# A change to a kernel

A Trainium2 kernel in Tile. Each change is traced through the code before it is run; then its result is given, and at the end why.

## The inputs

From the reference program:

~~~python
kernel_name = 'mk_xattn_ffn_d1_seqx_r4_fa3e8d'
~~~

The reference program's inputs, by name, type and shape:

~~~text
x: float32 [8, 256, 512]
fside_S2_0: float32 [256]
ctx_2048: float32 [8, 256, 512]
L0_xattn_k: float32 [32, 512]
L0_ffn_gate_w: float32 [8, 512]
L0_ffn_shared_wg: float32 [704, 512]
L0_ffn_shared_wu: float32 [704, 512]
L0_ffn_shared_wd: float32 [512, 704]
L0_ffn_exp_wg: float32 [8, 352, 512]
L0_ffn_exp_wu: float32 [8, 352, 512]
L0_ffn_exp_wd: float32 [8, 512, 352]
~~~

## The kernel

This version passes the check below. Parts that the changes do not touch are left out, as marked.

~~~python
from contextlib import ExitStack
import concourse.bass as bass
import concourse.tile as tile
from concourse import mybir
from concourse.masks import make_identity
from concourse._compat import with_exitstack
F32 = mybir.dt.float32
I32 = mybir.dt.int32
AF = mybir.ActivationFunctionType
ALU = mybir.AluOpType
AX = mybir.AxisListType
PE = mybir.EngineType.PE
P = 128
B, D, L = 8, 256, 512
NH = 8
H = D // NH
NT = 16
R = D // NT
NTOK = NT * P
NLB = L // P
NCHUNK = 4
TPC = NT // NCHUNK
TC = TPC * P
NEXP = 8
FF = 352
F_TILES = [(0, 128), (128, 128), (256, 96)]
SFF = 2 * FF
NSF = 6
LAST = SFF % P
HT = TC // 2
NGU = 2 * NLB * FF
NWD = len(F_TILES) * L
Q = 32
NQ = P // Q
HALVES = 2 * NTOK // P
CPE = NTOK // P
SQUARES = (7, 8, 9, 11, 12, 13, 14)
NFIX = 2
NPURE, NPAIR, NFOUR, NCOND = 25, 4, 4, 32
NFIXED = NFIX * NEXP
NDYN = NPURE - NFIXED
FIXED_ENDS = 2 + 2 * NFIX
NMIX = NPAIR + NFOUR
NSURE, NHALF = NPURE + NMIX, NMIX + NCOND
NBLK = NPURE + NHALF
OWN = [e for n in range(2) for e in range(n, NEXP, 2)]
OWN_ROWS = [P - Q if e % 2 else P // 2 for e in range(NEXP)]
SURE_ENDS = 2 * NDYN + NPAIR
FOURS = 1000
HP = P // 2
SIN, SOUT = (0, 0, 1, 1), (0, 1, 1, 0)
BIN, BOUT = (1, 3, 0, 2), (0, 2, 1, 3)
STRAIGHT, TURNED = (6, 7, 4, 5, 3, 2, 5, 4), (2, 3)
TZ = [(d, d - 1) for d in STRAIGHT] + [(d - 1, d) for d in TURNED] + [(1, 0), (0, 1)]
NTZ = len(TZ) * HP
TZ_AT = {(0, 3): 0, (1, 3): 2, (0, 1): 4, (1, 2): 4, (0, 2): 6, (2, 3): 8}
TZ_10, TZ_01 = 10, 11
H9 = 10
EPS = 1e-5
CTXBUFS, TZBUFS = 4, 3
WARM, FILL = 5, 1
LATE = 2
SCALE = 2.5
# ... lines 64 to 78 left out
):
    nc = tc.nc
    V, G, A, T, S = nc.vector, nc.gpsimd, nc.scalar, nc.tensor, nc.sync
    ctx.enter_context(tc.manual_schedule())
    PS = bass.MemoryType.PSUM
    def pool(name, bufs=1, stack=ctx, **kw):
        return stack.enter_context(tc.tile_pool(name=name, bufs=bufs, **kw))
# ... lines 86 to 97 left out
    def load_tile(t):
        if t < NT:
            x1[t] = cvp.tile([P, L], F32, tag="x1", name=f"x1_{t}")
            S.dma_start(out=x1[t], in_=xv[t])
            ctxT[t] = cvp.tile([P, NLB + 2, B, R], F32, tag="ctx", name=f"ctxT_{t}", bufs=CTXBUFS)
            S.dma_start(out=ctxT[t], in_=cT[t])
    def load_residual(t):
        if 0 <= t < NT:
            x2[t] = shp.tile([P, L], F32, tag="x2", name=f"x2_{t}", bufs=9)
            S.dma_start(out=x2[t], in_=x[t])
    def load_toeplitz(h):
        if h < H:
            tzs[h] = cvp.tile([P, NTZ], F32, tag="tz", name=f"tz_{h}", bufs=TZBUFS)
            S.dma_start(out=tzs[h], in_=toep[h])
# ... lines 112 to 115 left out
    ones = const.tile([P, P], F32, name="ones")
    G.memset(ones, 1.0)
    A.activation(const.tile([P, 1], F32, name="table_first"), ones[:, :1], AF.Sqrt)
    filler = rows.tile([P, 2 * P], F32, tag="xg", name="filler")
    G.memset(filler, 0.0)
    ident = kept.tile([P, P], F32, name="ident")
    make_identity(nc, ident)
    skip_sb = const.tile([P, D], F32, name="skip_sb")
    S.dma_start(out=skip_sb, in_=skip.partition_broadcast(P))
    gw_sb = const.tile([P, NLB, 32], F32, name="gw_sb")
    G.memset(gw_sb, 0.0)
    S.dma_start(out=gw_sb[:, :, :NEXP], in_=gwT.rearrange("(k p) e -> p k e", p=P))
    load_tile(2)
    rank = const.tile([P, NEXP], F32, name="rank")
    base = const.tile([P, NEXP], F32, name="base")
# ... lines 131 to 133 left out
    upper = const.tile([P, P], F32, name="upper")
# ... lines 135 to 144 left out
    def iota(name, n, step, mult, base=0, dtype=F32):
        t = const.tile([P, n], dtype, name=name)
        G.iota(
            t,
            pattern=[[step, n]],
            base=base,
            channel_multiplier=mult,
            allow_small_or_imprecise_dtypes=True,
        )
        return t
    tokoff = iota("tokoff", NT, P, 1, base=-NTOK)
    lane = iota("lane", 1, 0, 1)
    place = const.tile([P, NEXP], F32, name="place")
    G.tensor_copy(place, base)
    xn_d = dram.tile([NTOK + 2 * P, L], F32, name="xn_d")
    xv_d = [dram.tile([P, L], F32, name=f"xv_d{t}") for t in range(NT)]
    cv_d = {t: dram.tile([P, L], F32, name=f"cv_d{t}") for t in SQUARES}
    NCOL = NEXP * CPE
    table = dram.tile([P * NCOL, 2], F32, name="table")
    zero = rows.tile([P, L], F32, tag="xg", name="zero")
    G.memset(zero, 0.0)
    S.dma_start(out=table.rearrange("(p c) f -> p (c f)", p=P), in_=zero[:, : 2 * NCOL])
    for at in (slice(NTOK, NTOK + P), slice(NTOK + P, NTOK + 2 * P)):
        S.dma_start(out=xn_d[at, :], in_=zero)
        S.dma_start(out=out[at, :], in_=zero)
    entries = const.tile([P, NCHUNK, TPC, 2, 2], F32, name="entries")
    masks = []
    for n in range(2):
# ... lines 173 to 175 left out
        masks.append(const.tile([P, 2 * TPC + 1, NEXP], F32, name=f"mask{n}"))
        G.memset(masks[n], 0.0)
    wshd = held.tile([P, NSF, L], F32, name="wshd")
    wT = cvp.tile([P, NLB, 2, HT], F32, tag="wT", name="wT", bufs=1)
    wst_d = [dram.tile([P, 14 * P], F32, name=f"wst_d{ft}") for ft in range(NSF - 1)]
    raw, ups = {}, {}
    def raw_load(ft):
        if ft < 2:
            ups[ft] = shp.tile([P, 14, P], F32, tag="wst", name=f"wst_0_{ft}", bufs=2)
            raw[ft] = ups[ft].rearrange("p n m -> p (n m)")
        else:
            own, tag, n = (held, "hT", NSF * TC) if ft % 2 == 0 else (shp, "tb", 4 * TC)
            raw[ft] = own.tile([P, n], F32, tag=tag, name=f"raw_{ft}")[:, : 14 * P]
        S.dma_start(out=raw[ft][:, : 8 * P], in_=sgu[:, ft * 8 * P : (ft + 1) * 8 * P])
    def raw_sums(ft):
        def q(n):
            return raw[ft][:, n * 2 * P : (n + 1) * 2 * P]
        G.tensor_tensor(q(4), q(2), q(3), ALU.add)
        G.tensor_tensor(q(2), q(0), q(2), ALU.subtract)
        G.tensor_tensor(q(5), q(4), q(0), ALU.subtract)
        G.tensor_tensor(q(6), q(1), q(5), ALU.subtract)
    def raw_store(ft):
        S.dma_start(out=wst_d[ft], in_=raw.pop(ft))
    def load_up(n):
        c, ft = divmod(n, NSF)
        last = c == NCHUNK - 1
        if last and ft == 3:
            w = []
            for b0 in range(0, 14, NLB):
                part = rows.tile([P, NLB, P], F32, tag="xg", name=f"wst_{c}_{ft}_{b0}")
# ... lines 206 to 213 left out
        if last and ft == 2:
            flat = shp.tile([P, NLB * TC], F32, tag="xfT", name=f"wst_{c}_{ft}", bufs=2)
            w = flat[:, : 14 * P].rearrange("p (n m) -> p n m", m=P)
        elif last and ft == NSF - 1:
            flat = shp.tile([P, L], F32, tag="x2", name=f"wst_{c}_{ft}", bufs=9)
            w = flat.rearrange("p (n m) -> p n m", m=P)
        else:
            w = shp.tile([P, 14, P], F32, tag="wst", name=f"wst_{c}_{ft}", bufs=2)
# ... lines 222 to 227 left out
    def load_shared():
        S.dma_start(
            out=wshd[:, : NSF - 1], in_=sd[: (NSF - 1) * P].rearrange("(t p) d -> p t d", p=P)
        )
        for half in range(2):
            S.dma_start(
                out=wshd[half * LAST : (half + 1) * LAST, NSF - 1], in_=sd[(NSF - 1) * P :]
            )
    def shared_sums(parts, wT=wT):
        b11, b12 = [wshd[:, 0:2, n : n + HT] for n in (0, HT)]
        b21, b22 = [wshd[:, 2:4, n : n + HT] for n in (0, HT)]
        t1, t2, t3, t4 = [wT[:, n] for n in range(NLB)]
        if 0 in parts:
            G.tensor_tensor(t1, b12, b11, ALU.subtract)
            G.tensor_tensor(t2, b22, t1, ALU.subtract)
        if 1 in parts:
            G.tensor_tensor(t4, b21, t2, ALU.subtract)
            G.tensor_tensor(t3, b22, b12, ALU.subtract)
    def stats(mv, n, src):
        st = small.tile([P, V.BN_STATS_DIM], F32, tag="st", name=f"st{n}")
        V.bn_stats(st, src)
        V.bn_aggr(mv, st)
    eps = const.tile([P, 1], F32, name="eps")
    G.memset(eps, EPS)
    def root(n, var, scale):
        r = small.tile([P, 1], F32, tag="rstd", name=f"rstd{n}", bufs=3)
        A.activation(r, var, AF.Sqrt, scale=scale, bias=eps)
        return r
    def sums_of(src, scratch, n):
        mean = small.tile([P, 1], F32, tag="mean", name=f"mean{n}")
        var = small.tile([P, 1], F32, tag="var", name=f"var{n}")
        A.activation(scratch, src, AF.Identity, accum_out=mean)
        A.mul(mean, mean, -1.0 / L)
        A.activation(scratch, src, AF.Square, bias=mean, accum_out=var)
        return mean, var
    def bias(n, mean, r, sign):
        nb = small.tile([P, 1], F32, tag="nb", name=f"nb{n}", bufs=3)
        V.tensor_scalar(nb, mean, r, sign, ALU.mult, ALU.mult)
        return nb
    def rstd_of(mv, n):
        r = root(n, mv[:, 1:2], 1.0)
        V.reciprocal(r, r)
        nb = small.tile([P, 1], F32, tag="nb", name=f"nb{n}", bufs=3)
        V.scalar_tensor_tensor(nb, mv[:, 0:1], -1.0, r, ALU.mult, ALU.mult)
        return r, nb
    def normed(xn, src, rb):
        A.activation(xn, src, AF.Identity, scale=rb[0], bias=rb[1])
    def transposed(dst, src, n):
        pt = ps_tp.tile([P, NLB, P], F32, tag="tp", name=f"pt{n}")
        for k in range(NLB):
            T.transpose(pt[:, k, :], src[:, k * P : (k + 1) * P], ident)
        A.copy(dst, pt)
    vT, convT, xfT, xn1, xn2 = {}, {}, {}, {}, {}
    def make_first_vT():
        vT[0] = cvp.tile([P, NLB, B, R], F32, tag="vT", name="vT_0", bufs=2)
        xn = xn1.pop(0)
        own = ps_tp.tile([P, NLB, P], F32, tag="tp", name="ptv_own")
        pt = ps_tp.tile([P, NLB, P], F32, tag="tp", name="ptv_0")
# ... lines 286 to 289 left out
        kvs[0] = cvp.tile([P, NLB, B, NH, NH], F32, tag="kv", name="kv_0")
# ... lines 291 to 294 left out
    def make_vT(t):
        vT[t] = cvp.tile([P, NLB, B, R], F32, tag="vT", name=f"vT_{t}", bufs=2)
        transposed(vT[t].rearrange("p k b r -> p k (b r)"), xn1.pop(t), f"v_{t}")
    xq = {}
    def quarters(key, rows_d):
        own, tag = (rows, "xT") if key == ("f", NT - 2) else (cvp, "xq")
        xq[key] = own.tile([P, NQ, P], F32, tag=tag, name=f"xq_{key[0]}{key[1]}", bufs=3)
        for q in range(NQ):
            S.dma_start(
                out=xq[key][q * Q : (q + 1) * Q],
                in_=rows_d[:, q * P : (q + 1) * P].rearrange("(c b) m -> b c m", b=Q),
            )
    def squares_T(dst, key):
        V.transpose(
            dst.rearrange("p k (c b) -> p c k b", b=Q),
            xq.pop(key).rearrange("p c (k a) -> p c k a", a=Q),
        )
    ahead = {}
    def first_sums(t):
        if t >= NT:
            return
        xn1[t] = cvp.tile([P, NQ, NLB, Q], F32, tag="xn1", name=f"xn1_{t}", bufs=2)
        ahead[t] = sums_of(x1[t], xn1[t].rearrange("p s k a -> p (s k a)"), f"1_{t}")
    def first_root(t):
        mean, var = ahead[t]
        ahead[t] = mean, root(f"1_{t}", var, 1.0 / L)
    def first_bias(t):
        mean, r = ahead.pop(t)
        V.reciprocal(r, r)
        rb = r, bias(f"1_{t}", mean, r, 1.0)
        ahead[t] = rb
    def first_norm(t):
        rb = ahead.pop(t)
        xn = xn1.pop(t)
        normed(xn, x1.pop(t).rearrange("p (k s a) -> p s k a", s=NQ, a=Q), rb)
        A.dma_start(out=xv_d[t], in_=xn.rearrange("p s k a -> p (s k a)"))
    def square_vT(t):
        vT[t] = cvp.tile([P, NLB, B, R], F32, tag="vT", name=f"vT_{t}", bufs=2)
        squares_T(vT[t].rearrange("p k b r -> p k (b r)"), ("v", t))
    def second_norm(t, rb):
        own, tag, n = (rows, "xg", 4) if t == NT - 1 else (cvp, "xn2", 2)
        xn = own.tile([P, L], F32, tag=tag, name=f"xn2_{t}", bufs=n)
        normed(xn, x2[t], rb)
        if t < NT - 1:
            A.dma_start(out=xn_d[t * P : (t + 1) * P, :], in_=xn)
            return
        xn2[t] = rows.tile([P, NLB, NQ, Q], F32, tag="xg", name="xn2_kqa")
        A.copy(xn2[t], xn.rearrange("p (q k a) -> p k q a", q=NQ, a=Q))
        S.dma_start(out=xn_d[t * P : (t + 1) * P, :], in_=xn)
    def xfT_of(t):
        c, i = divmod(t, TPC)
        if i == 0:
            xfT[c] = shp.tile([P, NLB, TPC, P], F32, tag="xfT", name=f"xfT_{c}", bufs=2)
        return xfT[c][:, :, i, :]
    def square_xfT(t):
        squares_T(xfT_of(t), ("f", t))
    def make_xfT(t):
        transposed(xfT_of(t), xn2.pop(t).rearrange("p k q a -> p (k q a)"), f"f_{t}")
    kvs, kss, boths = {}, {}, {}
    def head_cols(h):
        t, hh = divmod(h, 2)
        return t, slice(hh * NH, (hh + 1) * NH)
    def multiply(engine, h, at, v):
        t, cols = head_cols(h)
        engine.tensor_tensor(
            kvs[h][:, at],
            v[:, :, cols].unsqueeze(2).to_broadcast([P, B, NH, NH]),
            ctxT[t][:, at, :, cols].unsqueeze(3).to_broadcast([P, B, NH, NH]),
            ALU.mult,
        )
    def make_kv(h):
        if h >= H:
            return
        if h > 0:
            kvs[h] = cvp.tile([P, NLB, B, NH, NH], F32, tag="kv", name=f"kv_{h}")
# ... lines 370 to 372 left out
        if h >= H9:
            ks = rows.tile([P, L], F32, tag="xg", name=f"ks_{h}")
            flat = kv.rearrange("p k b j i -> p k (b j i)")
            G.tensor_tensor(ks, flat[:, BIN.index(0)], flat[:, BIN.index(1)], ALU.add)
            td = cvp.tile([P, 2, P], F32, tag="td", name=f"td_{h}", bufs=2)
# ... lines 378 to 380 left out
    def conv_products(h, between=None):
        kv, tz = kvs.pop(h).rearrange("p k b j i -> p k (b j i)"), tzs.pop(h)
        nine = h >= H9
        if nine:
            ks, td = kss.pop(h)
            same = ps_tp.tile([P, L], F32, tag="tp", name=f"same_{h}")
        pss = {
            n: ps_acc.tile([P, 2, B, NH, NH], F32, tag="acc", name=f"cv_{h}_{n}")
# ... lines 389 to 396 left out
        left = [list(n) for n in total]
        def product(lb, w, x, cols=whole):
            here = [n for n in range(2) if cols.start <= n * HP < cols.stop]
            first = left[lb][here[0]] == total[lb][here[0]]
            for n in here:
                left[lb][n] -= 1
            return T.matmul(
                banks[lb][cols],
                lhsT=w,
                rhs=x,
                start=first,
                stop=all(left[lb][n] == 0 for n in here),
            )
        def of(at, n=2, rows=whole):
            return tz[rows, at * HP : (at + n) * HP]
        def diagonal():
            def corner(lb, same_in, same_out):
                n = SIN[lb] if same_in else 1 - SIN[lb]
                at = TZ_01 if (n == 0) == (same_in == same_out) else TZ_10
                cols = half[SOUT[lb] if same_out else 1 - SOUT[lb]]
                return product(lb, of(at, 1, half[n]), kv[half[n], BIN.index(lb)], cols)
# ... lines 418 to 421 left out
            tc.add_manual_dep(
# ... lines 423 to 433 left out
        else:
            order = [(0, 1), (2, 3)]
            T.matmul(same, lhsT=of(TZ_AT[0, 2]), rhs=ks, start=True, stop=True)
            again, turned = [
                rows.tile([P, L], F32, tag="xg", name=f"{name}_{h}") for name in ("same", "turned")
# ... lines 439 to 456 left out
    def weigh(h, n, ps):
        t, cols = head_cols(h)
        if t not in convT:
            own, tag = (rows, "picked") if t == NT - 1 else (cvp, "conv")
            convT[t] = own.tile([P, NLB, B, R], F32, tag=tag, name=f"convT_{t}", bufs=2)
# ... lines 462 to 465 left out
        prod = cvp.tile([P, 2 * B, NH, NH], F32, tag="prod", name=f"prod_{h}_{n}", bufs=1)
# ... lines 467 to 480 left out
    BY_HEAD = "p k b (h i) -> p (k b h) i"
    def skip_products(h):
# ... lines 483 to 485 left out
        if t not in skips:
            own, tag, n = (rows, "picked", 2) if t == NT - 1 else (cvp, "skip", 2)
            skips[t] = own.tile([P, NLB, B, R], F32, tag=tag, name=f"skip_{t}", bufs=n)
# ... lines 489 to 494 left out
    def skip_sum(t):
        if t >= NT:
            return
        n = 2 * B * 2
        sums[t] = small.tile([P, 3 * n], F32, tag="w", name=f"w_{t}")
        V.tensor_reduce(
            sums[t][:, : 2 * n], skips[t].rearrange(BY_HEAD, i=NH), AX.X, ALU.add
        )
    def skip_turn(t):
        if t >= NT:
            return
        n = 2 * B * 2
        for half in range(2):
            A.copy(
                sums[t][half * HP : (half + 1) * HP, 2 * n :],
                sums[t][(1 - half) * HP : (2 - half) * HP, :n],
            )
    def skip_spread(t):
        if t >= NT:
            return
        G.tensor_tensor(
            skips[t].rearrange(BY_HEAD, i=NH),
            ctxT[t][:, 2:].rearrange(BY_HEAD, i=NH),
            sums.pop(t)[:, 2 * B * 2 :].unsqueeze(2).to_broadcast([P, NLB * B * 2, NH]),
            ALU.mult,
        )
    def add_skip(t):
        V.tensor_tensor(convT[t], convT[t], skips.pop(t), ALU.add)
    res = {}
    def residual_T(t):
        pt = ps_tp.tile([P, NLB, P], F32, tag="tp", name=f"ptr_{t}")
        for k in range(NLB):
            T.transpose(pt[:, k, :], convT[t][:, k].rearrange("p b r -> p (b r)"), ident)
        res[t] = pt
    def residual_squares(t):
        rt = rows.tile([P, NQ, NLB, Q], F32, tag="xT", name=f"rt_{t}", bufs=3)
# ... lines 531 to 534 left out
        S.dma_start(out=cv_d[t], in_=rt.rearrange("p j k a -> p (j k a)"))
        rd = rows.tile([P, NQ, NLB, Q], F32, tag="xT", name=f"rd_{t}", bufs=3)
# ... lines 537 to 542 left out
    def add_residual(t):
        if t not in SQUARES:
            add_residual_T(t)
            return
        V.tensor_tensor(x2[t], x2[t], res.pop(t), ALU.add)
    def add_residual_T(t):
        ps = res.pop(t).rearrange("p k (i a) -> p k i a", a=Q)
        v = x2[t].rearrange("p (i k a) -> p k i a", i=NQ, a=Q)
        V.tensor_tensor(v, v, ps, ALU.add)
    lg, plT, picks = {}, {}, {}
    scatters = []
    def route_logits(c):
        pl = ps_tp.tile([P, TC], F32, tag="tp", name=f"pl_{c}")
        for k in range(NLB):
            T.matmul(
                pl[32 * k : 32 * (k + 1)],
                lhsT=gw_sb[:, k, :],
                rhs=xfT[c][:, k].rearrange("p i t -> p (i t)"),
                start=True,
                stop=True,
            )
        lg[c] = small.tile([P, TC], F32, tag="lg", name=f"lg_{c}")
        A.copy(lg[c], pl)
    def route_T(c):
        plT[c] = ps_tp.tile([P, TPC, P], F32, tag="tp", name=f"plT_{c}")
        for i in range(TPC):
            T.transpose(plT[c][:, i, :], lg[c][:, i * P : (i + 1) * P], ident)
    shape = [P, TPC, NEXP]
    def along(t):
        return t.unsqueeze(2).to_broadcast(shape)
    def route_scores(c, between=None):
        logit = small.tile(shape, F32, tag="logit", name=f"logit_{c}")
        V.tensor_reduce(
            logit,
            plT[c].rearrange("p i (k e) -> p i e k", k=NLB)[:, :, :NEXP, :],
            AX.X,
            ALU.add,
        )
        if between:
            between()
        A.activation(plT[c][:, :, :NEXP], logit, AF.Sigmoid)
    def route_pick(c):
        def rt(name, s=shape, dtype=F32):
            return small.tile(s, dtype, tag=name, name=f"{name}_{c}")
        ps = plT.pop(c)
        def pt(n, m=NEXP):
            return ps[:, :, 32 * n : 32 * n + m]
        score, left, key = pt(0), pt(1), pt(2)
        best = rt("best", [P, TPC])
        top, sel = [], []
        for n in range(2):
            src = left if n else score
            top.append(rt(f"top{n}", [P, TPC]))
            sel.append(rt(f"sel{n}"))
# ... lines 597 to 601 left out
            if n == 0:
                V.scalar_tensor_tensor(left, sel[0], -2.0, score, ALU.mult, ALU.add)
        second, den = pt(3, 1)[:, :, 0], ps[:, :, 3 * 32 + 1]
        V.tensor_reduce(second, left, AX.X, ALU.max)
        V.tensor_tensor(den, top[0], second, ALU.add)
        V.tensor_scalar(den, den, 1e-20, 1.0 / SCALE, ALU.add, ALU.mult)
# ... lines 608 to 616 left out
    def route_ranks(c):
        _, _, mask = picks[c]
        ps = ps_tp.tile([P, TPC + 1, NEXP], F32, tag="tp", name=f"rk_{c}")
        for n in range(TPC + 1):
            T.matmul(
                ps.rearrange("p i e -> p (i e)"),
                lhsT=ones if n else upper,
                rhs=mask[:, TPC - n : 2 * TPC + 1 - n].rearrange("p i e -> p (i e)"),
                start=(n == 0),
                stop=(n == TPC),
            )
        ranks[c] = ps
    def route_places(c):
        def rt(name, s=shape, dtype=F32):
            return small.tile(s, dtype, tag=name, name=f"{name}_{c}")
        sel, entry, _ = picks.pop(c)
        ps = ranks.pop(c)
# ... lines 634 to 640 left out
        for n in range(2):
            at, to = rt("at"), rt(f"to{n}", [P, TPC], I32)
            V.tensor_tensor(at, pos, sel[n], ALU.mult)
            with nc.allow_low_precision(reason="whole numbers below 2**14"):
                V.tensor_reduce(to, at, AX.X, ALU.add)
            for i in range(TPC):
                ins = G.indirect_dma_start(
                    out=table,
                    out_offset=bass.IndirectOffsetOnAxis(ap=to[:, i : i + 1], axis=0),
                    in_=entry[:, i, n, :],
                    in_offset=None,
                    bounds_check=P * NCOL - 1,
                    oob_is_err=True,
                )
                tc.declare_no_dep(ins.ins, group="table", reason="no two rows have one place")
                tc.add_to_no_dep_group("table", ins.ins)
                scatters.append(ins)
    hTs, tbs = {}, {}
    owed = []
    def token_sums(c, engine):
        tb = tbs[c] = shp.tile([P, 4, 2, HT], F32, tag="tb", name=f"tb_{c}")
        b11, b12, b21, b22 = [
            xfT[c][:, k : k + 2].rearrange("p k i t -> p k (i t)")[:, :, n : n + HT]
            for k in (0, 2)
            for n in (0, HT)
        ]
        t1, t2, t3, t4 = [tb[:, n] for n in range(4)]
        engine.tensor_tensor(t1, b12, b11, ALU.subtract)
        engine.tensor_tensor(t2, b22, t1, ALU.subtract)
        engine.tensor_tensor(t4, b21, t2, ALU.subtract)
        engine.tensor_tensor(t3, b22, b12, ALU.subtract)
    def seven(pair, w, moving, g, u):
        b11, b21, b22, t = moving
        first, second = slice(0, HT), slice(HT, TC)
        p11, p12, p21, p22 = [pair[:, n, at] for n in range(2) for at in (first, second)]
        products, copied = {0: [], 1: []}, {0: [], 1: []}
        def free_of(ins, others):
            for other in others:
                tc.declare_no_dep(ins.ins, other.ins, reason="it is of the other bank")
        def product(bank, ps, a, x, start=False):
            for k in range(2):
                ins = T.matmul(
                    ps,
                    lhsT=w[2 * a + k],
                    rhs=x[:, k],
                    start=start and k == 0,
                    stop=k == 1,
                    skip_group_check=True,
                )
                free_of(ins, copied[1 - bank])
                products[bank].append(ins)
        def copy(bank, to, ps):
            ins = A.copy(to, ps)
            free_of(ins, products[1 - bank])
            copied[bank].append(ins)
        def front():
            product(1, p22, 0, b11, True)
            yield
            product(0, p12, 4, t[:, 0], True)
            yield
        def front_copies():
            copy(1, g[:, first], p22)
            copy(0, u[:, second], p12)
        def back():
# ... lines 705 to 714 left out
            yield
            copy(1, u[:, first], p22)
        return front, front_copies, back, free_of, products, copied
    begun = {}
    def begin_seven(c, ft):
# ... lines 720 to 723 left out
        if ft == 0:
            hTs[c] = held.tile([P, NSF, TC], F32, tag="hT", name=f"hT_{c}")
        pair = ps_acc.tile([P, 2, TC], F32, tag="acc", name=f"gu_{c}_{ft}")
        g = shp.tile([P, TC], F32, tag="g", name=f"g_{c}_{ft}", bufs=2)
        u = hTs[c][:, ft, :]
        def rhs(k, at):
            return xfT[c][:, k : k + 2].rearrange("p k i t -> p k (i t)")[:, :, at]
        first, second = slice(0, HT), slice(HT, TC)
        moving = rhs(0, first), rhs(2, first), rhs(2, second), tbs[c]
        front, front_copies, back, free_of, products, copied = seven(pair, w, moving, g, u)
        def gate():
            ask(n)
            ins = V.tensor_tensor(pair[:, 0], pair[:, 0], g, ALU.add)
            free_of(ins, products[1] + copied[1][-1:])
            silu = A.activation(g, pair[:, 0], AF.Silu)
            count_on()
            def up(parts=(0, 1)):
                if 0 in parts:
                    ins = V.tensor_tensor(pair[:, 1], pair[:, 1], u, ALU.add)
                    free_of(ins, [silu])
                    count_on()
                if 1 in parts:
                    V.tensor_tensor(u, pair[:, 1], g, ALU.mult)
                    count_on()
            return up
        return front, front_copies, back, gate
    def is_seven(c, ft):
        return ft < NSF - 1
    def seven_step(c, ft):
        at = up_step, c, ft
        if at not in begun:
            begun[at] = begin_seven(c, ft)
            yield from begun[at][0]()
            begun[at][1]()
        _, _, back, gate = begun.pop(at)
        yield from back()
        owed.append(gate)
    counts_left = []
    def count_on():
        for rest in counts_left:
            next(rest, None)
    asks, held_back = [], [False]
    def ask(n):
        if held_back[0]:
            asks.append(n)
        else:
            load_next(n)
    def ask_held():
        held_back[0] = False
        while asks:
            load_next(asks.pop(0))
    def load_next(n):
        most = (NCHUNK - 1) * NSF - 1
        ahead = {most: (n + 2, n + 3, n + 6, n + 4), most + 1: (n + 4,)}
        for m in ahead.get(n, (n + 2,) if n < most else ()):
            load_up(m)
    def up_step(c, ft):
# ... lines 781 to 786 left out
        g = ps_acc.tile([P, 2, TC], F32, tag="acc", name=f"gu_{c}_{ft}")[:, 0]
# ... lines 788 to 792 left out
        sg = shp.tile([P, TC], F32, tag="g", name=f"sg_{c}_{ft}", bufs=2)
        alone = c == NCHUNK - 2
        A.activation(sg[:w], g[:w], AF.Sigmoid if alone else AF.Silu)
        def rest():
            load_next(n)
            if alone:
                V.tensor_tensor(sg[:w], sg[:w], g[:w], ALU.mult)
            for half in range(2):
                V.tensor_tensor(
                    by_half(hTs[c][half * w : (half + 1) * w, ft], half),
                    by_half(sg[:w], half),
                    by_half(u, half),
                    ALU.mult,
                )
        owed.append(rest)
    def by_half(a, half):
        return a.rearrange("p (i h t) -> p i h t", h=2, t=P)[:, :, half]
    pair, both = [], []
    def down_step(c, i):
        settle()
        t = c * TPC + i
        if i % 2 == 0:
            both.append(ps_acc.tile([P, 2, L], F32, tag="acc", name=f"dn_{t}"))
        ps = both[-1][:, i % 2]
        for ft in range(NSF - 1):
# ... lines 818 to 826 left out
        if i % 2 == 0:
            return
        for half, (tt, pp) in enumerate(pair):
            at = slice(half * LAST, (half + 1) * LAST)
            j = tt - c * TPC
# ... lines 832 to 841 left out
        def rest():
            for tt, pp in ready:
                V.tensor_tensor(x2[tt], pp, x2[tt], ALU.add)
                (A if tt >= NT - TPC else S).dma_start(
                    out=out[tt * P : (tt + 1) * P, :], in_=x2[tt]
                )
        owed.append(rest)
    down_sums, late_wT = {}, []
    def make_down_sums(c, i, engine=G, to=None):
        h = hTs[c]
        a, b = [slice((i + n) * P, (i + n + 1) * P) for n in range(2)]
        if to is None:
            s = xfT[c].rearrange("p k i t -> p (k i t)")[:, i * 3 * P :]
            to = [s[:, n * 2 * P : (n + 1) * 2 * P] for n in range(3)]
# ... lines 856 to 863 left out
    def begin_down(c, i):
        h, tt = hTs[c], c * TPC + i
        acc = ps_acc.tile([P, 2, L], F32, tag="acc", name=f"dn_{tt}")
        own, tag = (rows, "picked") if c == NCHUNK - 2 else (shp, "g")
        g, u = [own.tile([P, L], F32, tag=tag, name=f"dg_{tt}_{n}", bufs=2) for n in range(2)]
        first, second = slice(0, HT), slice(HT, L)
        sums = wT if c < NCHUNK - 2 else late_wT[0]
        moving = wshd[:, 0:2, first], wshd[:, 2:4, first], wshd[:, 2:4, second], sums
        front, front_copies, back, free_of, products, copied = seven(
            acc, down_sums.pop((c, i)), moving, g, u
        )
        return front, front_copies, back, (acc, g, u, free_of, copied)
    def down_seven(c, i):
        settle()
        at = down_seven, c, i
        if at not in begun:
# ... lines 880 to 882 left out
        _, _, back, (acc, g, u, free_of, copied) = begun.pop(at)
# ... lines 884 to 908 left out
        def rest():
            for n, part in enumerate((g, u)):
                t = tt + n
                V.tensor_tensor(acc[:, n], acc[:, n], part, ALU.add)
                V.tensor_tensor(x2[t], acc[:, n], x2[t], ALU.add)
                (A if t >= NT - TPC else S).dma_start(
                    out=out[t * P : (t + 1) * P, :], in_=x2[t]
                )
        owed.append(rest)
    def is_begun(f, *a):
        return f is down_seven or f is up_step and is_seven(*a)
# ... lines 920 to 931 left out
    def settle_first():
        later = [f() for f in owed]
        owed.clear()
        return [f for f in later if f]
    def settle():
        for f in settle_first():
            f()
    def g(name, s, dtype=F32):
        return const.tile(s, dtype, name=name)
    def block_experts():
        V.tensor_tensor(place, place, beyond, ALU.subtract)
        counts = small.tile([P, TC], F32, tag="lg", name="counts")
# ... lines 944 to 952 left out
        V.tensor_reduce(nblk, full, AX.X, ALU.add)
        left = g("left", [P, NEXP])
        V.scalar_tensor_tensor(left, nblk, -float(P), place, ALU.mult, ALU.add)
        V.tensor_scalar(halves, left, float(Q), None, ALU.is_gt)
        both_kinds = g("both_kinds", [P, NEXP])
        V.tensor_scalar(both_kinds, left, float(HP), None, ALU.is_gt)
        V.scalar_tensor_tensor(fours, left, 0.0, both_kinds, ALU.is_gt, ALU.add)
        V.tensor_tensor(fours, fours, halves, ALU.subtract)
        three = [P, 3, NEXP, NEXP]
# ... lines 962 to 981 left out
        ek = kept.tile([P, NDYN], I32, name="ek")
        with nc.allow_low_precision(reason="whole numbers below 8"):
            V.tensor_reduce(ek, past[:, :, : NEXP - 1], AX.X, ALU.add)
        V.tensor_tensor(past, past, gap.unsqueeze(1).to_broadcast(full_k), ALU.mult)
# ... lines 986 to 991 left out
        )
        V.tensor_scalar(pick[:, :NFIXED], fixed, lane, None, ALU.is_equal)
        return ek, pick, kinds, both_kinds, ends
    def half_experts(kinds, both_kinds, ends):
        nblk, halves, fours = [kinds[:, n] for n in range(3)]
        most = NEXP - 1
        V.tensor_scalar(nblk, nblk, 2.0, None, ALU.mult)
        first = g("first", [P, NEXP])
        V.tensor_tensor(first, nblk, first_of, ALU.add)
        bounds = g("bounds", [P, 2 * NEXP])
        V.tensor_scalar(bounds[:, :NEXP], ends[:, 0], 2.0, None, ALU.mult)
        begin = g("begin", [P, 1])
        V.tensor_scalar_max(begin, bounds[:, most:NEXP], 2.0 * NDYN)
        V.tensor_scalar(bounds[:, NEXP:], ends[:, 1], begin, None, ALU.add)
        skip_by = g("skip_by", [P, 2 * NEXP])
        V.tensor_scalar(skip_by[:, :NEXP], nblk, -1.0, float(HALVES), ALU.mult, ALU.add)
# ... lines 1008 to 1016 left out
        scratch = small.tile([P, TC], F32, tag="lg", name="past_half")
        past = scratch[:, : n * 2 * NEXP].rearrange("p (i e) -> p i e", e=2 * NEXP)
        half = g("half", [P, NHALF])
        for at in (slice(0, n), slice(n, NHALF)):
# ... lines 1021 to 1030 left out
        V.scalar_tensor_tensor(which, fours, float(FOURS), ends[:, 2], ALU.mult, ALU.add)
        V.tensor_tensor(first, first, both_kinds, ALU.add)
        V.scalar_tensor_tensor(first, first, float(FOURS), fours, ALU.add, ALU.mult)
        behind = g("behind", [P, 1])
        V.tensor_scalar_max(behind, bounds[:, 2 * NEXP - 1 :], float(SURE_ENDS))
        more_fours = fourno[:, NFOUR:]
        V.tensor_scalar(more_fours, more_fours, behind, None, ALU.subtract)
        V.scalar_tensor_tensor(
            more_fours, more_fours, float(FOURS + 1 + NFOUR), more_fours, ALU.is_ge, ALU.mult
        )
        eh = kept.tile([P, NHALF], I32, name="eh")
        any_half = g("any_half", [P, 2, NHALF])
        used = kept.tile([P, 1], I32, name="used")
# ... lines 1044 to 1051 left out
        )
        V.tensor_tensor(found, found, first.unsqueeze(1).to_broadcast(any_four), ALU.mult)
        yield
        four = g("four", [P, NFOUR + NCOND])
# ... lines 1056 to 1076 left out
        yield
        V.tensor_scalar(own_block, own_block, lane, None, ALU.is_equal)
        for n in range(2):
            V.tensor_scalar(any_half[:, n], half, float(-n), lane2, ALU.add, ALU.is_equal)
# ... lines 1081 to 1086 left out
    def load_table():
        tab = rows.tile([P, P, 2], F32, tag="picked", name="tab", bufs=2)
        ins = S.dma_start(out=tab, in_=table.rearrange("(k b) f -> k b f", b=P))
        for s in scatters:
            tc.add_manual_dep(
                ins.ins,
                s.ins.name,
                mybir.DependencyInfo(mybir.DependencyClass.Sync, mybir.DependencyReason.DATA),
                reason="the table's rows come from all of them",
            )
        return tab
    row = kept.tile([P, NBLK], I32, name="row")
    second_row = kept.tile([P - Q, NMIX], I32, name="second_row")
    gate = kept.tile([P, NBLK], F32, name="gate")
    def lay_rows(to, ps, name, at=slice(0, P)):
        spare = g(name, [P, to.shape[1]])
        V.scalar_tensor_tensor(
            spare[at], ps, 0.0, spare_rows[at, : to.shape[1]], ALU.is_equal, ALU.mult
        )
        V.scalar_tensor_tensor(to, ps, float(NTOK), spare[at], ALU.add, ALU.add)
    def slots(tab, pick):
        ps = ps_tp.tile([P, 2, NPURE], F32, tag="tp", name="slots_ps")
        for f in range(2):
            T.matmul(ps[:, f, :], lhsT=tab[:, :, f], rhs=pick, start=True, stop=True)
        lay_rows(row[:, :NPURE], ps[:, 0, :], "spare")
        V.tensor_copy(gate[:, :NPURE], ps[:, 1, :])
    def half_slots(any_half, own_block):
        ps = ps_tp.tile([P, 2, NHALF + NMIX], F32, tag="tp", name="halves_ps")
        second = ps_tp.tile([P, NMIX], F32, tag="tp", name="second_ps")
# ... lines 1116 to 1129 left out
        for cols, n in kinds_of:
# ... lines 1131 to 1136 left out
            )
        fours = slice(NPURE + NPAIR, NSURE)
        for n, (at, cols, src) in enumerate((
            (front, slice(NPURE, NBLK), slice(0, NHALF)),
            (slice(HP, P), slice(NPURE, NSURE), slice(NHALF, NHALF + NMIX)),
            (slice(Q, HP), fours, slice(NHALF + NPAIR, NHALF + NMIX)),
        )):
            lay_rows(row[at, cols], ps[at, 0, src], f"spare_{n}", at)
            V.tensor_copy(gate[at, cols], ps[at, 1, src])
        for cols, n in kinds_of:
            at = slice(0, n)
            lay_rows(second_row[at, cols], second[at, cols], f"spare_second_{n}", at)
    def first_of_all(t):
        mv = small.tile([P, V.BN_AGGR_DIM], F32, tag="mv", name=f"mvp_{t}")
        stats(mv, f"p_{t}", x1[t])
        xn1[t] = cvp.tile([P, L], F32, tag="xn1", name=f"xn1_{t}", bufs=2)
        r = root(f"p_{t}", mv[:, 1:2], 1.0)
        V.reciprocal(r, r)
        src, k = x1.pop(t), BIN.index(0)
        own = slice(k * P, (k + 1) * P)
        for at in (own, slice(0, k * P), slice((k + 1) * P, L)) if t == 0 else (slice(0, L),):
            V.tensor_scalar(xn1[t][:, at], src[:, at], mv[:, 0:1], r, ALU.subtract, ALU.mult)
    first_of_all(0)
    warm = ps_acc.tile([P, 2, L], F32, tag="acc", name="warm")[:, 0, : 2 * P]
    def fill(n):
        for _ in range(n):
            T.matmul(warm, lhsT=ones, rhs=filler, start=True, stop=True)
# ... lines 1164 to 1174 left out
    def iota_in(t, n, step, base):
        G.iota(
            t,
            pattern=[[step, n]],
            base=base,
            channel_multiplier=0,
            allow_small_or_imprecise_dtypes=True,
        )
# ... lines 1183 to 1186 left out
    not_after = const.tile([P, NEXP, NEXP], F32, name="not_after")
# ... lines 1188 to 1202 left out
    fixed = const.tile([P, NFIXED], F32, name="fixed")
# ... lines 1204 to 1210 left out
    spare_rows = const.tile([P, NHALF], F32, name="spare_rows")
# ... lines 1212 to 1240 left out
    def step():
        nonlocal done
        _, f, *a = next(todo)
        for _ in f(*a):
            pass
        done += 1
    for h in range(H):
# ... lines 1248 to 1256 left out
        for f, ft in raw_plan.get(h, ()):
# ... lines 1258 to 1261 left out
        ready = done < h - 10 and steps[done][0] <= h
        between = copies = None
        if c >= 0 and r == 7:
            make_down_sums(c, 0)
        if ready and is_begun(*steps[done][1:]):
            def between(at=steps[done][1:]):
                begun[at] = (begin_seven if at[0] is up_step else begin_down)(*at[1:])
                for _ in begun[at][0]():
                    pass
            def copies(at=steps[done][1:]):
                begun[at][1]()
# ... lines 1273 to 1276 left out
        def second_stats():
            add_residual(t - 1)
            mv = small.tile([P, V.BN_AGGR_DIM], F32, tag="mv", name=f"mv_{h}")
            stats(mv, f"2_{t}", x2[t - 1])
            return mv
        def second_bias(mv, r):
            V.reciprocal(r, r)
            return r, bias(f"2_{t}", mv[:, 0:1], r, -1.0)
        def put_second(rb):
            second_norm(t - 1, rb)
            quarters(("f", t - 1), xn_d[(t - 1) * P : t * P, :])
        def put_first():
            first_norm(t + 2)
            quarters(("v", t + 2), xv_d[t + 2])
# ... lines 1291 to 1367 left out
        for f, ft in raw_plan.get(h, ()):
# ... lines 1369 to 1404 left out
    def advance(n):
        for _ in range(n):
            next(products)
    conv_scope.close()
    wgu_pool = pool("wgu", side="right", reuse_waits="tile")
    wgu_sb = wgu_pool.tile([P, NEXP, NGU], F32, name="wgu_sb")
    def load_wgu(e, n=2):
        m = 2 * NLB
        A.dma_start(
            out=wgu_sb[:, e : e + n].rearrange("p e (c f) -> p (e c) f", f=FF),
            in_=egu[e * m : (e + n) * m].rearrange("c p f -> p c f"),
        )
# ... lines 1417 to 1427 left out
    mv = small.tile([P, V.BN_AGGR_DIM], F32, tag="mv", name="mv_last")
# ... lines 1429 to 1437 left out
        S.dma_start(out=out[t * P : (t + 1) * P, :], in_=x2[t])
# ... lines 1439 to 1444 left out
    s = [rows.tile([P, 4 * P], F32, tag="xT", name=f"down_sums_{n}", bufs=3) for n in range(2)]
# ... lines 1446 to 1464 left out
    for _ in counts_left.pop():
# ... lines 1466 to 1470 left out
    xn_q = xn_d.rearrange("t (q l) -> (t q) l", q=NQ)
    xgs, xTs, eks = {}, {}, {}
    late = []
    def send_late():
        while late:
            send, *half = late.pop()
            send(*half)
    picked_ds = {}
    def rows_in(b):
        return P if b < NSURE else HP
    def gather(b):
        n = rows_in(b)
        own = rows if b < NSURE else spare
        picked = own.tile([P, L], F32, tag="picked", name=f"picked_{b}", bufs=2 if b < NSURE else 1)
        G.indirect_dma_start(
            out=picked[:n],
            out_offset=None,
            in_=xn_d,
            in_offset=bass.IndirectOffsetOnAxis(ap=row[:n, b : b + 1], axis=0),
# ... lines 1490 to 1492 left out
        picked_d = dram.tile([n, L], F32, name=f"picked_d_{b}")
        S.dma_start(out=picked_d, in_=picked[:n])
        picked_ds[b] = picked_d
    def bring(b):
        n, picked_d = rows_in(b), picked_ds.pop(b)
        xgs[b] = (rows if b < NSURE else spare).tile([P, NQ, P], F32, tag="xg", name=f"xg_{b}")
        for q in range(NQ):
            S.dma_start(
                out=xgs[b][q * Q : (q + 1) * Q, : n // Q],
                in_=picked_d[:, q * P : (q + 1) * P].rearrange("(c b) m -> b c m", b=Q),
            )
    def load_ek(b):
        i = b - NPURE
        if b < NFIXED:
            eks[b] = [(slice(0, P), b // NFIX)]
            return
        e = nc.values_load(
# ... lines 1510 to 1515 left out
        n = (P if i < 0 else Q if NPAIR <= i < NMIX else HP)
        eks[b] = [(slice(0, n), e)]
        if 0 <= i < NMIX:
            eks[b] += [(slice(at, at + n), OWN[i]) for at in range(n, P, n)]
    def weights(sb, b, e, at, n):
        most = NEXP if b >= NFIXED else e + 1
        w = sb[:, :most].rearrange("p e f -> p (e f)")
        at = e * sb.shape[2] + at
        return w[:, at : at + n] if isinstance(e, int) else w[:, bass.ds(at, n)]
    def block_T(b):
        own = (rows, 3) if b < NSURE else (spare, 1)
        nq = rows_in(b) // Q
        xTs[b] = own[0].tile([P, NLB, NQ, Q], F32, tag="xT", name=f"xT_{b}", bufs=own[1])
        V.transpose(
            xTs[b][:, :, :nq].rearrange("p k c b -> p c k b"),
            xgs.pop(b)[:, :nq].rearrange("p c (k a) -> p c k a", a=Q),
        )
    AHEAD = 2
    REST_AT = 14
    seq = list(range(NPURE))
    for i in range(NMIX):
        seq.insert(8 + i + i // 4 * 6, NPURE + i)
    for k in range(AHEAD + 3):
        gather(seq[k])
        if k:
            bring(seq[k - 1])
    for k in range(AHEAD):
        load_ek(seq[k])
    advance(4 + 7 + NLB)
    block_T(seq[0])
    advance(5)
    block_T(seq[1])
    for _ in products:
        pass
    settle()
    block_T(seq[AHEAD])
    ps_scope.close()
    shared_scope.close()
    wd_pool = pool("wd", reuse_waits="tile")
    wd_sb = wd_pool.tile([P, NEXP, NWD], F32, name="wd_sb")
    def load_wd(e):
        if e >= NEXP:
            return
        wde = wd_sb[:, e].rearrange("p (t d) -> p t d", d=L)
        S.dma_start(
            out=wde[:, 0:2, :], in_=ed[e, 0 : 2 * P].rearrange("(t p) d -> p t d", p=P)
        )
        S.dma_start(out=wde[: FF - 2 * P, 2, :], in_=ed[e, 2 * P : FF])
    for e in range(AHEAD):
        load_wd(e)
    blk = pool("blk", 3, reuse_waits="tile")
    ps_y = pool("ps_y", 2, space=PS, reuse_waits="tile")
    ps_b = pool("ps_b", 2, space=PS, reuse_waits="tile")
    spare = pool("spare", reuse_waits="tile")
    ps_spare = pool("ps_spare", space=PS, reuse_waits="tile")
    NF = len(F_TILES)
    hs, hTb, sent = {}, {}, {}
    def up_products(k, ps, m, js, free_of=()):
        for j in js:
            for at, e in eks[k]:
                ins = T.matmul(
                    ps[at, m, :FF],
                    lhsT=xTs[k][:, j].rearrange("p c b -> p (c b)")[:, at],
                    rhs=weights(wgu_sb, k, e, (m * NLB + j) * FF, FF),
                    start=(j == 0),
                    stop=(j == NLB - 1),
                )
                for other in free_of:
                    tc.declare_no_dep(ins.ins, other.ins, reason="it is of the other bank")
    def block_up(k, last, between=None):
        n = rows_in(k)
        ps = (ps_b if k < NSURE else ps_spare).tile([P, 2, L], F32, tag="up", name=f"up_{k}")
        up_products(k, ps, 0, range(NLB))
        hk = (blk if k < NSURE else spare).tile([P, FF], F32, tag="h", name=f"h_{k}")
# ... lines 1590 to 1599 left out
        hp = blk.tile([P, NF, NQ, Q], F32, tag="h", name=f"hp_{k}")
        for q0, q1, n in ((0, NQ - 1, NF), (NQ - 1, NQ, NF - 1)):
            squares = slice(q0 * NF * Q, (q0 * NF + (q1 - q0) * n) * Q)
            V.tensor_tensor(
                hp[:, :n, q0:q1].rearrange("p t q a -> p q t a"),
# ... lines 1605 to 1609 left out
    def last_hT(k):
        hp = hs.pop(k).rearrange("p t q a -> p (t q a)")
        pt = ps_y.tile([P, NF, P], F32, tag="dn", name=f"hT_ps_{k}")
        hT = blk.tile([P, NF, NQ, Q], F32, tag="hT", name=f"hTb_{k}")
        for ft, (f0, fw) in enumerate(F_TILES):
            T.transpose(pt[:fw, ft], hp[:, f0 : f0 + fw], ident)
        A.copy(hT[:, : NF - 1].rearrange("p t c b -> p t (c b)"), pt[:, : NF - 1])
        V.tensor_copy(hT[:fw, NF - 1].rearrange("p c b -> p (c b)"), pt[:fw, NF - 1])
        hTb[k] = hT
    def block_hT(k):
        hk = hs.pop(k)
        hT = (blk if k < NSURE else spare).tile([P, NF, NQ, Q], F32, tag="hT", name=f"hTb_{k}")
        for c in range(rows_in(k) // Q):
            for q in range(NQ):
                n = min(NF, FF // Q - q * NF)
                V.transpose(
                    hT[q * Q : (q + 1) * Q, :n, c],
                    hk[c * Q : (c + 1) * Q, q * NF * Q : (q * NF + n) * Q].rearrange(
                        "p (t a) -> p t a", a=Q
                    ),
                )
        hTb[k] = hT
    def block_down(k):
        if k < NSURE:
            ps = ps_y.tile([P, L], F32, tag="dn", name=f"y_{k}")
        else:
            ps = ps_spare.tile([P, 2, L], F32, tag="up", name=f"y_{k}")[:, 0]
        hT = hTb.pop(k)
        for ft, (_, fw) in enumerate(F_TILES):
            for at, e in eks[k]:
                T.matmul(
                    ps[at],
                    lhsT=hT[:fw, ft].rearrange("p c b -> p (c b)")[:, at],
                    rhs=weights(wd_sb, k, e, ft * L, L)[:fw],
                    start=(ft == 0),
                    stop=(ft == NF - 1),
                )
        y = (blk if k < NSURE else spare).tile([P, L], F32, tag="y", name=f"ys_{k}", bufs=4 if k < NSURE else 1)
        n = rows_in(k)
        by = gate[:n, k : k + 1]
        of_A = L // 2 if k == seq[NSURE - 1] else L
        A.activation(y[:n, :of_A], ps[:n, :of_A], AF.Copy, scale=by)
        if of_A < L:
            V.tensor_scalar(y[:n, of_A:], ps[:n, of_A:], by, None, ALU.mult)
        def send(at, index, col):
            ins = G.indirect_dma_start(
                out=out,
                out_offset=bass.IndirectOffsetOnAxis(
                    ap=index[: at.stop - at.start, col : col + 1], axis=0
                ),
                in_=y[at],
                in_offset=None,
                bounds_check=NTOK + 2 * P - 1,
                oob_is_err=True,
                compute_op=ALU.add,
            )
            if index is row and col < NFIXED:
                sent[col] = ins
                if col % NFIX:
                    tc.declare_no_dep(
                        ins.ins, sent[col - 1].ins, reason="one expert has a token once"
                    )
        send(eks[k][0][0], row, k)
        if len(eks[k]) > 1:
            late.append((send, slice(eks[k][0][0].stop, P), second_row, k - NPURE))
    more = nc.values_load(
        used[0:1, 0:1], min_val=SURE_ENDS, max_val=SURE_ENDS + NCOND,
        skip_runtime_bounds_check_because="the rows fill at most so many halves",
    )
    def rest_of_blocks():
        with tc.If(more > SURE_ENDS):
            for b in range(NSURE, NBLK):
                gather(b)
                bring(b)
                load_ek(b)
                block_T(b)
                block_up(b, False)
                block_hT(b)
                block_down(b)
    last = NSURE - 1
    CLOSER = 4
    for k in range(NSURE):
        if k + AHEAD < NSURE:
            load_ek(seq[k + AHEAD])
        if k > 0:
            load_wd(k + 1)
        if k in (2, 4):
            load_wgu(NEXP - 3 + k // 2, 1)
        if k + AHEAD + 3 < NSURE:
            gather(seq[k + AHEAD + 3])
        if k + AHEAD + 2 < NSURE:
            bring(seq[k + AHEAD + 2])
        send_late()
        if k == REST_AT:
            rest_of_blocks()
        block_up(seq[k], k == last, (lambda: block_down(seq[last - 1])) if k == last else None)
        if k < last:
            block_hT(seq[k])
        if 0 < k < NSURE - AHEAD:
            block_T(seq[k + AHEAD])
        if 2 <= k <= CLOSER:
            block_down(seq[k - 2])
        if CLOSER <= k < last:
            block_down(seq[k - 1])
    ps = ps_b.tile([P, LATE, L], F32, tag="up", name="dn_late")
    cols = [slice((TPC - LATE + i) * P, (TPC - LATE + i + 1) * P) for i in range(LATE)]
    def late_products(i, fts):
        for ft in fts:
            T.matmul(
                ps[:, i],
                lhsT=hTs[last_c][:, ft, cols[i]],
                rhs=wshd[:, ft, :],
                start=(ft == 0),
                stop=False,
            )
    late_products(0, range(1))
    last_hT(seq[last])
    late_products(0, range(1, 2))
    block_down(seq[last])
    late_products(0, range(2, NSF - 1))
    late_rows = []
    for i in range(LATE):
        t = NT - LATE + i
        late_rows.append(blk.tile([P, L], F32, tag="y", name=f"late_{t}", bufs=4))
        S.dma_start(out=late_rows[i], in_=out[t * P : (t + 1) * P, :])
    late_products(1, range(NSF - 1))
    for i in range(LATE):
        at = slice(i * LAST, (i + 1) * LAST)
# ... lines 1738 to 1752 left out
def _orders():
    import numpy as np
    l = np.arange(L).reshape(NLB, 2, HP)
    ins = [l[mb, ::-1] if SIN[mb] else l[mb] for mb in BIN]
    outs = [l[lb, ::-1] if SOUT[lb] else l[lb] for lb in BOUT]
    ins, outs = [np.concatenate(o).reshape(L) for o in (ins, outs)]
    return ins, outs, outs.reshape(NLB, NQ, Q).transpose(1, 0, 2).reshape(L)
def _laid_out(a):
    import numpy as np
    def by_quarter(w):
        return w.reshape(NQ, NLB, Q, -1).transpose(1, 0, 2, 3).reshape(L, -1)
    ins, outs, rows = _orders()
# ... lines 1765 to 1769 left out
    ins, outs = np.argsort(rows)[ins], np.argsort(rows)[outs]
    lag = np.arange(HP)[None, :] - np.arange(HP)[:, None]
    padded = np.concatenate([np.zeros((H, P), np.float32), a["L0_xattn_k"]], axis=1)
    toep = np.concatenate(
# ... lines 1774 to 1790 left out
    gu = gu.reshape(NEXP, 2, FF, NQ, NLB, Q).transpose(0, 1, 4, 3, 5, 2)
    nf = len(F_TILES)
    squares = [q * nf + t for t in range(nf) for q in range(NQ) if q * nf + t < FF // Q]
    order = [s * Q + a for s in squares for a in range(Q)]
# ... lines 1795 to 1806 left out
def kernel(**inputs):
# ... lines 1808 to 1813 left out
    for name, a in given.items():
        a = _np.ascontiguousarray(a)
        arrays[f"in_{name}_dram"] = a
        args.append(
            nc.dram_tensor(
# ... lines 1819 to 1821 left out
    args.append(nc.dram_tensor("out_0_dram", (NTOK + 2 * P, L), F32, kind="ExternalOutput").ap())
# ... lines 1823 to 1828 left out
~~~

## The check

Each version is built for the chip and then run in the instruction-level simulator with its race detector on. The run must end, and the outputs must be finite and agree with the reference within bounds. A version can fail by a data race, a semaphore race, a deadlock, NaN or inf, wrong values, a read of memory that it has not written, or a refusal by the build. The simulator fills memory that was never written with NaN and refuses most reads of bytes that still belong to an earlier tile. Tile gives a tile its slot at its first write; tiles of one tag take their slots in the order in which the code first writes them, while other ready work may be reordered; a deadlock over slots is found when the kernel is built.

## Change 1, to the kernel above

~~~diff
--- before.py
+++ after.py
@@ -1630,27 +1630,30 @@
                 )
         hTb[k] = hT
     def block_down(k):
-        if k < NSURE:
-            ps = ps_y.tile([P, L], F32, tag="dn", name=f"y_{k}")
-        else:
-            ps = ps_spare.tile([P, 2, L], F32, tag="up", name=f"y_{k}")[:, 0]
+        wide = L // 2 if k == seq[NSURE - 1] else L
         hT = hTb.pop(k)
-        for ft, (_, fw) in enumerate(F_TILES):
-            for at, e in eks[k]:
-                T.matmul(
-                    ps[at],
-                    lhsT=hT[:fw, ft].rearrange("p c b -> p (c b)")[:, at],
-                    rhs=weights(wd_sb, k, e, ft * L, L)[:fw],
-                    start=(ft == 0),
-                    stop=(ft == NF - 1),
-                )
         y = (blk if k < NSURE else spare).tile([P, L], F32, tag="y", name=f"ys_{k}", bufs=4 if k < NSURE else 1)
         n = rows_in(k)
-        by = gate[:n, k : k + 1]
-        of_A = L // 2 if k == seq[NSURE - 1] else L
-        A.activation(y[:n, :of_A], ps[:n, :of_A], AF.Copy, scale=by)
-        if of_A < L:
-            V.tensor_scalar(y[:n, of_A:], ps[:n, of_A:], by, None, ALU.mult)
+        for first in range(0, L, wide):
+            if k < NSURE:
+                ps = ps_y.tile([P, L], F32, tag="dn", name=f"y_{k}_{first}")
+            else:
+                ps = ps_spare.tile([P, 2, L], F32, tag="up", name=f"y_{k}")[:, 0]
+            for ft, (_, fw) in enumerate(F_TILES):
+                for at, e in eks[k]:
+                    T.matmul(
+                        ps[at, :wide],
+                        lhsT=hT[:fw, ft].rearrange("p c b -> p (c b)")[:, at],
+                        rhs=weights(wd_sb, k, e, ft * L + first, wide)[:fw],
+                        start=(ft == 0),
+                        stop=(ft == NF - 1),
+                    )
+            A.activation(
+                y[:n, first : first + wide],
+                ps[:n, :wide],
+                AF.Copy,
+                scale=gate[:n, k : k + 1],
+            )
         def send(at, index, col):
             ins = G.indirect_dma_start(
                 out=out,
~~~

### Trace

1. The hunks, in order, all inside `block_down`.
   - The choice of `ps` (tag "dn" of `ps_y`, or tag "up" of `ps_spare`) moves into a loop. `wide` is 256 for the block `seq[NSURE - 1]`, else 512.
   - `hT = hTb.pop(k)`, the tile `y` and `n` now come before the products.
   - `for first in range(0, L, wide)` takes a PSUM tile per trip, named `y_{k}_{first}`. It writes `ps[at, :wide]` from weight columns `ft * L + first`.
   - One `A.activation` per trip writes `y[:n, first : first + wide]`. The split of the scaling between ScalarE and `V.tensor_scalar` is gone.
   - No pool, `bufs` or tag changes, and `send` is untouched.

2. Which block takes the two-trip path? NPURE is 25 and NMIX is 4 + 4 = 8, so NSURE is 33. The inserts go at `8 + i + i // 4 * 6`, giving positions 8, 9, 10, 11, 18, 19, 20, 21, so the list still ends in 24. Hence `seq[32]` is 24, below NSURE, and its PSUM tiles come from `ps_y`. Blocks 33 and up of `rest_of_blocks` have `wide` 512 and one trip, so the name `y_{k}` in the else arm is made once per block. The new names `y_24_0` and `y_24_256` differ from each other.

3. An ordinary block first, for instance 0. `range(0, 512, 512)` has the one trip `first = 0`. The matmuls write `ps[at, :512]`, the weights start at `ft * L + 0`, and the activation writes `y[:n, 0:512]` with `scale=gate[:n, k : k + 1]`. These operands equal the removed ones, since `of_A` was L there. A mixed block with two or four entries in `eks[k]` keeps its partition groups: `at` picks the partitions inside the same `ft` order, with the same start and stop flags.

4. Block 24, indices of the weights. `weights(wd_sb, k, e, ft * L + first, wide)[:fw]` forms `at = e * sb.shape[2] + at`, and `sb.shape[2]` is NWD = 3 · 512 = 1536. For `first = 0` the columns begin at 0, 512, 1024 within the expert; for `first = 256` at 256, 768, 1280; each runs 256 on. The largest end for expert 7 is 7 · 1536 + 1280 + 256 = 12288, exactly NEXP · NWD. As 24 ≥ NFIXED = 16, `most` is NEXP, so the view holds all 12288 columns. Output column `first + j` needs weight column `ft * L + first + j`, which is what is read, so each half gets its own weights.

5. Does block 24 have only one entry in `eks`? `load_ek` is partly left out, but `i = b - NPURE` is -1, so `n` is P and `eks[b] = [(slice(0, n), e)]`; `0 <= i` fails. Three matmuls per trip, six in all, with `e` a loaded value. The address expressions are of the same form as in `up_products`, where a dynamic block forms one for each of four `j` in each `m`.

6. Accumulation and zero regions. Trip one: ft 0 with start, ft 1 plain, ft 2 with stop, on its own tile. Trip two starts on another tile. Could the second start clear written-bits that the first still needs? The Trainium skill's PSUM page says a starting matmul clears the bits, not the data, over the bank it writes. The first group has ended by then, and two live PSUM tiles share no bank, so nothing is cleared under an open group. The late products, which stay open around this block, are in `ps_b`, another pool and another bank.

7. Slots of "dn", two of them. At the last step `between` runs `block_down(seq[31])`, which takes one slot. `last_hT` takes the other for `pt`. Then `y_24_0` needs the slot of block 31's output, and `y_24_256` needs that of `pt`. Could that wait close a cycle? Block 31's tile is freed after its `A.activation`, which stands before `last_hT` in program order. `pt` is freed after `A.copy(hT[:, : NF - 1]...` and `V.tensor_copy(hT[:fw, NF - 1]...`, both written before `block_down(seq[last])`. The products of block 24 read `hT`, so they must wait for those copies already. No wait points forward, and the build has no cycle to find.

8. Bank conflict between ScalarE and TensorE. ScalarE reads `y_24_0` while TensorE writes `y_24_256`: different tiles, hence different banks. ScalarE's read of `pt` against the second trip's writes is ordered by the slot's release. The late products that follow write the `ps_b` tile, not a bank under evacuation.

9. Who writes `y` before it is sent? For block 24, `n` is 128 and `at` in `send(eks[k][0][0], row, k)` is `slice(0, 128)`. Trip one writes columns 0 to 255, trip two 256 to 511. All 512 are written under the name that `send` reads as `in_=y[at]`. The scatter depends on two ScalarE writes instead of one ScalarE and one VectorE write, and Tile makes its waits from those accesses. The result is also the same product, `ps * gate`, by `AF.Copy` with the per-partition scale that every other block uses.

10. Does the moved `tile()` call for `y` upset the order in which tiles take the four slots? The slot is taken at the first write, which is still the activation. The order of first writes stays block 31, block 24, then the two `late_rows` loads, so the tiles take their slots in the same order. Four live tiles fit four slots.

11. What goes with the removed `V.tensor_scalar`? It waited for the matmuls, for the `A.activation` before it, for the slot of `y` and for `gate`. Later VectorE work printed here depends on none of that through it, and Tile derives each instruction's own waits. The lines from 1738 to 1752 are left out; `late_rows` still comes from `out` by a DMA that is written after the scatter, and that pair of accesses is untouched.

12. Legality and names. ScalarE reads float32 PSUM and writes SBUF at byte offset 1024 for the second half, a multiple of 4. A moving width of 256 is within one bank. `ft`, `fw`, `at` and `e` do not overwrite `n`, `first` or `wide`, and `send` takes `at` as its own parameter. `hT` is popped once, before the loop, so trip two still holds it; its rows are read only up to `fw`, as `last_hT` wrote them.

13. Weighing. Every suspicion closed. The riskiest new access is the first write of `y_24_256`, which reuses the slot of `pt`. It is closed by the two copies in `last_hT` that precede it and on which its own operand depends. The forecast is that this version passes, with the last block's output computed in two halves of equal value.

Verdict before the run: it passes the check (chance of passing: 94 in 100).

### Result

The version passed the check.

## Why change 1 passed

A near version failed with a data race:

~~~text
PsumBankConflict: PSUM bank conflict (core 0): Activation READ(y_24_7288) and the earlier DVE READ(y_24_7288) both use PSUM bank 1, partitions 0-31, and nothing orders them: the earlier instruction is DVE instruction #1219 and engine Activation is only synchronized with DVE instructions through #1218.
[cut]
~~~

From that version to this one:

~~~diff
--- before.py
+++ after.py
@@ -1631,26 +1631,28 @@
         hTb[k] = hT
     def block_down(k):
-        if k < NSURE:
-            ps = ps_y.tile([P, L], F32, tag="dn", name=f"y_{k}")
-        else:
-            ps = ps_spare.tile([P, 2, L], F32, tag="up", name=f"y_{k}")[:, 0]
+        wide = L // 2 if k == seq[NSURE - 1] else L
         hT = hTb.pop(k)
-        for ft, (_, fw) in enumerate(F_TILES):
-            for at, e in eks[k]:
-                T.matmul(
-                    ps[at],
-                    lhsT=hT[:fw, ft].rearrange("p c b -> p (c b)")[:, at],
-                    rhs=weights(wd_sb, k, e, ft * L, L)[:fw],
-                    start=(ft == 0),
-                    stop=(ft == NF - 1),
-                )
         y = (blk if k < NSURE else spare).tile([P, L], F32, tag="y", name=f"ys_{k}", bufs=4 if k < NSURE else 1)
         n = rows_in(k)
-        by = gate[:n, k : k + 1]
-        of_A = L // 2 if k == seq[NSURE - 1] else L
-        left = A.activation(y[:n, :of_A], ps[:n, :of_A], AF.Copy, scale=by)
-        if of_A < L:
-            right = V.tensor_scalar(y[:n, of_A:], ps[:n, of_A:], by, None, ALU.mult)
-            tc.declare_no_dep(right.ins, left.ins, reason="other columns")
+        for first in range(0, L, wide):
+            if k < NSURE:
+                ps = ps_y.tile([P, L], F32, tag="dn", name=f"y_{k}_{first}")
+            else:
+                ps = ps_spare.tile([P, 2, L], F32, tag="up", name=f"y_{k}")[:, 0]
+            for ft, (_, fw) in enumerate(F_TILES):
+                for at, e in eks[k]:
+                    T.matmul(
+                        ps[at, :wide],
+                        lhsT=hT[:fw, ft].rearrange("p c b -> p (c b)")[:, at],
+                        rhs=weights(wd_sb, k, e, ft * L + first, wide)[:fw],
+                        start=(ft == 0),
+                        stop=(ft == NF - 1),
+                    )
+            A.activation(
+                y[:n, first : first + wide],
+                ps[:n, :wide],
+                AF.Copy,
+                scale=gate[:n, k : k + 1],
+            )
         def send(at, index, col):
             ins = G.indirect_dma_start(
~~~

The near version broke at the evacuation of the last block's product out of PSUM by two engines at once. In the near version, `left = A.activation(...)` and `right = V.tensor_scalar(...)` read different columns of one `ps`, a [128, 512] float32 tile of 2 KiB per partition, which is one bank. `tc.declare_no_dep(right.ins, left.ins, reason="other columns")` removed their ordering. The message names that pair: Activation READ and the earlier DVE READ of `y_24_7288`, bank 1, partitions 0-31.

The deciding rule is in the Trainium skill's PSUM page, and the message agrees: two engines may not touch the same bank and 32-partition quadrant at once, reads against reads and disjoint columns included. Distinct columns of `y` do not help the shared source.

Here `ps = ps_y.tile([P, L], F32, tag="dn", name=f"y_{k}_{first}")` gives each half its own tile, and only `A.activation(` reads it. The matmuls of the second half write another bank while ScalarE empties the first. The original kernel had the same two readers without the `declare_no_dep`, so Tile's ordering of same-bank accesses protected it. The values hold because `ft * L + first` selects the matching weight columns.

The trace in hindsight. The forecast was right. Steps 6 and 8 rightly cover the engines that remain: separate live tiles have separate banks, so TensorE and ScalarE do not collide. Step 9 notes that the VectorE write is gone, but no step says that two engines reading one bank was the hazard avoided. Steps 7 and 10 mislabel: "Block 31's tile" and "stays block 31, block 24" are false, since `seq[31]` is block 23; position 31 was meant, and block 31 is a mixed block. The slot argument survives. Step 7 also rests on when `between` is called in the partly left-out `block_up`; step 5 rests partly on left-out `load_ek`, and step 11 leaves unprinted lines open. The result settles for the simulator that slots, weight indices and scatter order hold. A chip run: not run.

To carry over. When work on one tile is split by columns between ScalarE and VectorE, check the PSUM bank they both read as well as the output columns; where nothing else orders the two, a declared independence is sound only if both are separate.
